# A change to a kernel

A Trainium2 kernel in raw Bass. Each change is traced through the code before it is run; then its result is given, and at the end why.

## The inputs

From the reference program:

~~~python
kernel_name = 'mk_sandwich_d2_jaxref_r8_c09c84'
~~~

The reference program's inputs, by name, type and shape:

~~~text
L0_attn_x: float32 [16, 512, 128]
L0_attn_w_qkv: float32 [3072, 128]
L0_attn_w_out: float32 [128, 1024]
L0_ffn_centroids: float32 [8, 128]
L0_ffn_ln_g: float32 [128]
L0_ffn_ln_b: float32 [128]
L0_ffn_w1: float32 [8, 128, 512]
L0_ffn_b1: float32 [8, 512]
L0_ffn_w2: float32 [8, 512, 128]
L0_ffn_b2: float32 [8, 128]
L1_attn_Wqkv: float32 [128, 384]
L1_attn_bqkv: float32 [384]
L1_attn_Wout: float32 [128, 128]
L1_attn_bout: float32 [128]
L1_ffn_W1: float32 [128, 512]
L1_ffn_b1: float32 [512]
L1_ffn_quantum_phases: float32 [512]
L1_ffn_quantum_weights_real: float32 [512]
L1_ffn_quantum_weights_imag: float32 [512]
L1_ffn_W2: float32 [512, 128]
L1_ffn_b2: float32 [128]
~~~

## The kernel

This version passes the check below. Parts that the changes do not touch are left out, as marked.

~~~python
from collections import namedtuple
from contextlib import ExitStack
import numpy as np
import concourse.bass as bass
from concourse import mybir
F32 = mybir.dt.float32
F32R = mybir.dt.float32r
BF16 = mybir.dt.bfloat16
I32 = mybir.dt.int32
ALU = mybir.AluOpType
ACT = mybir.ActivationFunctionType
AX_X = mybir.AxisListType.X
# ... lines 13 to 16 left out
def l0_attention(nc, x_in, w_l0, wo_l0, rope_l0, masks_q, masks_k, ident_in, x1, mean, comb1):
    NB, T, C = x_in.shape
    NT = T // 128
    HD = 64
    PAIRS = wo_l0.shape[1]
# ... lines 22 to 25 left out
    QD = 32
# ... lines 27 to 30 left out
    x_v = x_in.rearrange("b (t p) c -> b p t c", p=128)
    with ExitStack() as ctx:
        def sb(name, shape, dt=F32):
            return ctx.enter_context(nc.sbuf_tensor("a_" + name, shape, dt))
        def ps(name, shape):
            return ctx.enter_context(nc.psum_tensor("a_" + name, shape, F32))
        def sem(name):
            return ctx.enter_context(nc.semaphore("a_" + name))
# ... lines 39 to 44 left out
        ident = sb("ident", [128, 128])
        identb = sb("identb", [128, 128], BF16)
        ones = sb("ones", [128, QD])
        xpre = sb("xpre", [128, NT, C])
        xres = sb("xres", [128, NT, C])
        turn = sb("turn", [128, T])
# ... lines 51 to 71 left out
        comb = sb("comb", [128, NT])
# ... lines 73 to 83 left out
        loaded = sem("loaded")
# ... lines 85 to 124 left out
        NLOADS = 4
# ... lines 126 to 144 left out
        def use_of(b, k, s, what, left):
            u = uses.index((what, s))
            last = left + s <= PAIRS
# ... lines 148 to 155 left out
        def program(engine, step):
            many = 10 * PAIRS
# ... lines 158 to 170 left out
        def _(sp):
            sp.dma_start(xpre[:], x_v[0]).then_inc(xpre_in, 16)
            sp.dma_start(ident[:], ident_in).then_inc(ident_loaded, 16)
            sp.dma_start(w_whole, w_l0).then_inc(w_loaded, 16)
            sp.dma_start(rope[:], rope_l0).then_inc(loaded, 16)
            sp.dma_start(mq[:], masks_q).then_inc(loaded, 16)
            sp.dma_start(mk[:], masks_k).then_inc(loaded, 16)
            sp.dma_start(wo_sb[:], wo_l0).then_inc(loaded, 16)
            sp.wait_ge(proj_done, 1)
            sp.dma_start(xpre[:], x_v[1]).then_inc(xpre_in, 16)
            sp.dma_start(xres[:], x_v[0]).then_inc(xres_in, 16)
            def step(b, k, s, before, left):
# ... lines 183 to 189 left out
                if due(s, LOAD_X, before, left):
# ... lines 191 to 194 left out
                    sp.dma_start(xpre[:], x_v[e]).then_inc(xpre_in, 16)
                if due(s, LOAD_RES, before, left) and before >= LOAD_RES + PAIRS:
                    e = batch_of(b, s, LOAD_RES)
                    sp.wait_ge(x1_ready, e)
                    sp.dma_start(xres[:], x_v[e]).then_inc(xres_in, 16)
            program(sp, step)
        @block.gpsimd
        def _(pool):
            nc.gpsimd.memset(neg_half[:], -0.5).then_inc(const_set, 1)
            nc.gpsimd.memset(ones[:], 1.0).then_inc(const_set, 1)
            for k in range(2):
                nc.gpsimd.memset(kB[k][:, 0:WIN], 0.0).then_inc(const_set, 1)
            def factors(b):
                pool.wait_ge(stats1, b + 1)
                nc.gpsimd.tensor_tensor(comb[:], ve[:], neg_half[:], ALU.pow).then_inc(comb_ready, 1)
            def sum_factors(b):
                pool.wait_ge(sum_stats, b + 1)
                nc.gpsimd.tensor_tensor(comb1[:, bass.ds(NT * b, NT)], ve3[:], neg_half[:], ALU.pow).then_inc(sum_step, 1)
# ... lines 213 to 217 left out
            pool.wait_ge(loaded, 16 * NLOADS)
            def step(b, k, s, before, left):
                n = PAIRS * b + s
                if alive(0, before, left):
                    pool.wait_ge(swapped[s % 2], 64 * (PAIRS // 2 * b + s // 2 + 1))
                    for side in range(2):
                        nc.gpsimd.tensor_tensor(other[s % 2][:, side, :], other[s % 2][:, side, :], rope[:, 1, :],
                                                ALU.mult).then_inc(rope2_done, 1)
# ... lines 226 to 239 left out
        def _(act):
# ... lines 241 to 252 left out
            nc.scalar.copy(identb[:], ident[:]).then_inc(identb_ready, 1)
# ... lines 254 to 308 left out
        def _(dve):
            def statistics(b):
# ... lines 311 to 320 left out
                nc.vector.tensor_scalar(ve[:], mv1[:, :, 1], 1.0 + 1e-6, 1e-11, ALU.mult, ALU.add).then_inc(stats1, 1)
# ... lines 322 to 327 left out
            def turned_low(b, k):
                dve.wait_ge(xnT_hi_ready, b + 1)
                nc.vector.tensor_tensor(xnT_lo[k][:], turn[:], xnT_hi[k][:], ALU.subtract).then_inc(xnT_ready, 1)
# ... lines 331 to 334 left out
            nc.vector.tensor_tensor(w_lo[:], w_whole, w_hi[:], ALU.subtract).then_inc(w_ready, 1)
            dve.wait_ge(loaded, 16 * NLOADS)
# ... lines 337 to 348 left out
            def output(b):
# ... lines 350 to 356 left out
                nc.vector.tensor_tensor(x1[:, bass.ds(NT * b, NT), :], ysb[:], xres[:], ALU.add).then_inc(x1_ready, 1)
            def sum_statistics(b):
# ... lines 359 to 372 left out
                nc.vector.tensor_scalar(ve3[:], mv3[:, :, 1], 1.0 + 1e-5, 1e-10, ALU.mult, ALU.add).then_inc(sum_stats, 1)
            def step(b, k, s, before, left):
                n = PAIRS * b + s
                if alive(0, before, left):
                    if before >= 4:
                        dve.wait_ge(st_done, 2 * (n - 3))
                    for side, (what, dst) in enumerate((("q", qT[s % 4]), ("k", kT[s % 4]))):
                        use, bank, _ = use_of(b, k, s, what, left)
                        dve.wait_ge(copied, use + 1)
                        nc.vector.tensor_tensor(dst[:], proj[bank][:, 0:T], rope[:, 0, :], ALU.mult).then_inc(rope_done, 1)
                if due(s, LOW_X, before, left):
                    turned_low(batch_of(b, s, LOW_X), 1 - k)
                if s % 2 == 1 and alive(LAG_REST, before, left):
                    quad, _ = quad_of(b, s, LAG_REST)
                    dve.wait_ge(av_done, 2 * quad + 2)
                    nc.vector.tensor_tensor(oT[:, 2 * ((s - LAG_REST) // 2 % 2) + 1, :], o_ps[:, 0:T], rden[:],
                                            ALU.mult).then_inc(norm_done, 1)
# ... lines 390 to 414 left out
                if s % 2 == 0 and alive(LAG_HEAD, before, left):
# ... lines 416 to 418 left out
                    nc.vector.tensor_tensor(oT[:, 2 * ((s - LAG_HEAD) // 2 % 2), :], o_ps[:, 0:T], rden[:],
                                            ALU.mult).then_inc(norm_done, 1)
            program(dve, step)
        @block.tensor
        def _(pe):
# ... lines 424 to 461 left out
            pe.wait_ge(loaded, 16 * NLOADS)
# ... lines 463 to 520 left out
            def sums(k_p):
                for t in range(NT):
                    for i in range(4):
                        ins = nc.tensor.matmul(o_ps[QD * i:QD * (i + 1), 128 * t:128 * t + widths[t]], ones[:],
# ... lines 525 to 536 left out
            def step(b, k, s, before, left):
# ... lines 538 to 574 left out
                    pe.wait_ge(exp_done, 8 * quad + 8)
                    if before >= LAG_SUM + 2:
                        pe.wait_ge(norm_done, 2 * quad)
                    sums(chunk % 2)
                if s % 2 == 0 and alive(LAG_HEAD, before, left):
                    quad, chunk = quad_of(b, s, LAG_HEAD)
                    pe.wait_ge(rden_done, quad + 1)
                    if chunk == 0:
                        use, _, _ = use_of(b if s >= LAG_HEAD else b - 1, k, V_FIRST - 1, "v", left + s - V_FIRST + 1)
# ... lines 584 to 596 stand in the diff
        def ps(name, shape):
            return ctx.enter_context(nc.psum_tensor("b_" + name, shape, F32))
        def sem(name):
            return ctx.enter_context(nc.semaphore("b_" + name))
        cent = sb("cent", [128, E])
        gamma = sb("gamma", [128, 1])
        beta = sb("beta", [128, 1])
# ... lines 604 to 609 stand in the diff
        sign = sb("sign", [128, E, TILES], I32)
        key = sb("key", [128, E, TILES], I32)
        half_i = sb("half_i", [128, E, TILES], I32)
        half_j = sb("half_j", [128, E, TILES], I32)
        hi1 = sb("hi1", [128, E, TILES])
        lo1 = sb("lo1", [128, E, TILES])
        free = sb("free", [128, TILES])
        place = sb("place", [128, TILES])
        a1 = sb("a1", [128, TILES])
# ... lines 619 to 629 left out
        first = sb("first", [128, TIES])
# ... lines 631 to 642 left out
        all_ps = ps("all", [128, 512])
        loaded = sem("loaded")
        zz_ready = sem("zz_ready")
        zz_turned = sem("zz_turned")
        nT_ready = sem("nT_ready")
        sc_done = sem("sc_done")
        sc_kept = sem("sc_kept")
        chain = sem("chain")
        cnt_ready = sem("cnt_ready")
# ... lines 652 to 660 stand in the diff
            for m in range(4):
                one(m, m % 2)
            with engine.Fori(2, GROUPS // 2) as i:
                for k in range(2):
                    one(2 * i + k, k)
        def at_least(m, n):
            return not isinstance(m, int) or m >= n
        block = ctx.enter_context(nc.Block())
        @block.sync
        def _(sp):
            sp.dma_start(cent[:], cent_t).then_inc(loaded, 16)
            sp.dma_start(gamma[:], ln_g).then_inc(loaded, 16)
            sp.dma_start(beta[:], ln_b).then_inc(loaded, 16)
# ... lines 674 to 686 stand in the diff
            def one(m, k):
                act.wait_ge(zz_turned, m + 1)
                if at_least(m, 2):
                    act.wait_ge(sc_done, m - 1)
                nc.scalar.activation(nT[k][:], tp[k][:], ACT.Identity, bias=beta[:], scale=gamma[:]).then_inc(nT_ready, 1)
            groups(act, one)
        @block.tensor
        def _(pe):
            pe.wait_ge(loaded, 16 * NLOADS)
            def scores(m, k):
# ... lines 697 to 699 left out
                for t in range(G4):
                    ins = nc.tensor.matmul(sp_ps[k][:, t * E:(t + 1) * E], nT[k][:, t * 128:(t + 1) * 128], cent[:],
                                           start=True, stop=True)
                ins.then_inc(sc_done, 1)
            def one(m, k):
                pe.wait_ge(zz_ready, m + 1)
                if at_least(m, 2):
                    pe.wait_ge(nT_ready, m - 1)
                for t in range(G4):
                    ins = nc.tensor.transpose(tp[k][:, t * 128:(t + 1) * 128], zz[k][:, t, :], ident[:])
                ins.then_inc(zz_turned, 1)
                if at_least(m, 1):
                    scores(m - 1, 1 - k)
            groups(pe, one)
            scores(GROUPS - 1, 1)
            def ranks(flags, n):
                pe.wait_ge(tied_ready, n)
                nc.tensor.matmul(pre_ps[:, 0:TILES], before[:], flags[:], start=True, stop=True)
                nc.tensor.matmul(all_ps[:, 0:TILES], ones[:], flags[:], start=True, stop=True).then_inc(rank_ready, 1)
            with pe.Fori(0, E - 1) as e:
                for n in range(CNT):
                    pe.wait_ge(cnt_ready, CNT * e + n + 1)
                    nc.tensor.matmul(tot[:, 0:TIES], ones[:], count[:], start=True, stop=True).then_inc(tot_ready, 1)
                ranks(tied, 2 * e + 1)
                ranks(taken, 2 * e + 2)
            ranks(taken, 2 * (E - 1) + 1)
        @block.vector
        def _(dve):
# ... lines 728 to 733 left out
            nc.vector.memset(free[:], 1.0)
            nc.vector.memset(place[:], 0.0)
# ... lines 736 to 741 left out
            for k in range(TIES):
                nc.vector.memset(first[:, k:k + 1], float((k + 1) * 4 ** (DIGITS - 1) + 1))
            def kept(m, k):
                dve.wait_ge(sc_done, m + 1)
                nc.vector.tensor_copy(score[:, :, bass.ds(m * G4, G4)],
                                      sp_ps[k][:, 0:G4 * E].rearrange("p (t e) -> p e t", e=E)).then_inc(sc_kept, 1)
            def one(m, k):
                if at_least(m, 2):
                    dve.wait_ge(zz_turned, m - 1)
                for u in range(G4):
                    t = m * G4 + u
                    ins = nc.vector.tensor_scalar(zz[k][:, u, :], x1[:, t, :], mean[:, bass.ds(t, 1)],
                                                  comb[:, bass.ds(t, 1)], ALU.subtract, ALU.mult)
                ins.then_inc(zz_ready, 1)
                if at_least(m, 2):
                    kept(m - 2, k)
# ... lines 758 to 769 left out
            def expert(e, last):
# ... lines 771 to 780 left out
                def search(values, needed, thr):
                    nc.vector.memset(thr[:], 1.0)
                    link(nc.vector.tensor_copy(tries[:], first[:]))
                    for d in reversed(range(DIGITS)):
# ... lines 785 to 794 left out
                        if d:
                            ins = nc.vector.scalar_tensor_tensor(tries[:], digit[:].to_broadcast([128, TIES]),
                                                                 float(4 ** d), tries_base[:], ALU.mult, ALU.add)
                            step[0] += 2
                            ins.then_inc(chain, 1)
                            nc.vector.scalar_tensor_tensor(thr[:], digit[:], float(4 ** d), thr[:],
                                                           ALU.mult, ALU.add).then_inc(chain, 1)
                            dve.wait_ge(chain, PER * e + done + step[0] - 1)
                        else:
                            link(nc.vector.scalar_tensor_tensor(thr[:], digit[:], 1.0, thr[:], ALU.mult, ALU.add))
                def ranked(flags_done, n):
                    flags_done.then_inc(tied_ready, 1)
                    dve.wait_ge(rank_ready, n)
                    link(nc.vector.tensor_tensor_scan(run[:], one_col[:], all_ps[:, 0:TILES], 0.0, ALU.mult, ALU.add))
                    link(nc.vector.tensor_tensor(run[:], run[:], all_ps[:, 0:TILES], ALU.subtract))
                    link(nc.vector.tensor_tensor(rank[:], run[:], pre_ps[:, 0:TILES], ALU.add))
                if last:
                    ins = nc.vector.tensor_copy(taken[:], free[:])
                    ranked(ins, 2 * e + 1)
                else:
                    link(nc.vector.tensor_tensor(a1[:], hi1[:, e, :], free[:], ALU.mult))
# ... lines 816 to 819 left out
                    link(nc.vector.tensor_tensor(need[1][:], need[0][:], tot[:, 0:1], ALU.subtract))
                    link(nc.vector.tensor_tensor(b1[:], eq[:], lo1[:, e, :], ALU.mult))
# ... lines 822 to 824 left out
                    nc.vector.tensor_tensor(need[2][:], need[1][:], tot[:, 0:1], ALU.subtract)
                    ins = nc.vector.tensor_scalar(tied[:], b1[:], thr[1][:], None, ALU.is_equal)
                    ranked(ins, 2 * e + 1)
                    link(nc.vector.scalar_tensor_tensor(eq[:], rank[:], need[2][:], tied[:], ALU.is_lt, ALU.mult))
                    link(nc.vector.tensor_tensor(above[:], above[:], above2[:], ALU.add))
                    link(nc.vector.tensor_tensor(eq[:], eq[:], above[:], ALU.add))
                    ins = nc.vector.tensor_copy(taken[:], eq[:])
                    ranked(ins, 2 * e + 2)
                link(nc.vector.scalar_tensor_tensor(run[:], rank[:], base[:], taken[:], ALU.add, ALU.mult))
                nc.vector.tensor_tensor(place[:], place[:], run[:], ALU.add)
                nc.vector.tensor_tensor(free[:], free[:], taken[:], ALU.subtract)
# ... lines 836 to 847 stand in the diff
    NF = F // 128
# ... lines 849 to 854 stand in the diff
        def sb(name, shape, dt=F32):
            return ctx.enter_context(nc.sbuf_tensor("c_" + name + "_", shape, dt))
        def ps(name, shape):
            return ctx.enter_context(nc.psum_tensor("c_" + name + "_", shape, F32))
        def sem(name):
            return ctx.enter_context(nc.semaphore("c_" + name))
        gamma = sb("gamma", [128, 1])
        beta = sb("beta", [128, 1])
        ident = sb("ident", [128, 128])
# ... lines 864 to 867 left out
        xs = [sb(f"xs_{k}", [128, NT, C]) for k in range(U)]
# ... lines 869 to 871 left out
        comb = [sb(f"comb_{k}", [128, NT]) for k in range(U)]
# ... lines 873 to 877 left out
        hT = [sb(f"hT_{k}", [128, CH]) for k in range(2)]
        gT = [sb(f"gT_{k}", [128, NF, CH]) for k in range(2)]
        yT = sb("yT", [128, CH])
# ... lines 881 to 887 left out
        in_ps = [ps(f"in_{k}", [128, CH]) for k in range(2)]
        h_ps = [ps(f"h_{k}", [128, CH]) for k in range(2)]
        y_ps = [ps(f"y_{k}", [128, CH]) for k in range(2)]
        back_ps = [ps(f"back_{k}", [128, CH]) for k in range(2)]
        loaded = sem("loaded")
        w_in = [sem(f"w_in{k}") for k in range(2)]
        xs_in = [sem(f"xs_in{k}") for k in range(U)]
# ... lines 895 to 912 left out
        def chunks(engine, one):
            for u in range(U):
                one(0, u, u == 0, False)
            with engine.Fori(1, TURNS - 1) as i:
                for u in range(U):
                    one(i, u, False, False)
            for u in range(U):
                one(TURNS - 1, u, False, True)
        block = ctx.enter_context(nc.Block())
        @block.sync
        def _(sp):
            def weights(e, k):
                sp.dma_start(w1[k][:], w1_d[e]).then_inc(w_in[k], 16)
# ... lines 926 to 941 stand in the diff
                        sp.wait_ge(yT_ready, c + 1)
                        weights(2 * (i + 1) + u // 2, u // 2)
                    sp.wait_ge(x2_ready, c + 1)
# ... lines 945 to 953 stand in the diff
        def _(pool):
            nc.gpsimd.memset(neg_half[:], -0.5).then_inc(const_set, 1)
            pool.wait_ge(const_set, 1)
            def factors(c, k):
                pool.wait_ge(stats, c + 1)
                nc.gpsimd.tensor_tensor(comb[k][:], vb[:], neg_half[:], ALU.pow).then_inc(comb_ready, 1)
                nc.gpsimd.tensor_tensor(rstd[k][:], va[:], neg_half[:], ALU.pow).then_inc(rstd_ready, 1)
# ... lines 961 to 975 stand in the diff
            def turn_in(c, k):
                act.wait_ge(turned, c + 1)
                nc.scalar.activation(hT[k % 2][:], in_ps[k % 2][:], ACT.Identity, bias=beta[:],
                                     scale=gamma[:]).then_inc(hT_ready, 1)
            act.wait_ge(loaded, 16 * 3)
            turn_in(0, 0)
            def second(c, u):
                act.wait_ge(y_done, c + 1)
                nc.scalar.activation(yT[:], y_ps[u % 2][:], ACT.Identity, bias=b2[u // 2][:]).then_inc(yT_ready, 1)
            def one(i, u, first, last):
                c = U * i + u
                w = u // 2
                if u % 2 == 0:
                    act.wait_ge(w_in[w], 64 * (i + 1))
                for f in range(NF):
                    act.wait_ge(h_done, NF * c + f + 1)
                    nc.scalar.activation(gT[u % 2][:, f, :], h_ps[f % 2][:], ACT.Gelu_apprx_tanh,
                                         bias=b1[w][:, f:f + 1]).then_inc(gelu_done, 1)
                    if f == 1 and not first:
                        second(c - 1, (u - 1) % U)
                    if f == 2 and not (last and u == U - 1):
                        turn_in(c + 1, u + 1)
            chunks(act, one)
            second(U * TURNS - 1, U - 1)
        @block.vector
        def _(dve):
            def statistics(c, i, k):
                dve.wait_ge(xs_in[k], 16 * (i + 1))
                for t in range(NT):
                    last = nc.vector.bn_stats(st[k % 2][:, t, :], xs[k][:, t, :])
                last.then_inc(stat_step, 1)
                dve.wait_ge(stat_step, 3 * c + 1)
                nc.vector.memset(mark[:], 0.0)
                for t in range(NT):
                    last = nc.vector.bn_aggr(mv[k][:, t, :], st[k % 2][:, t, :])
                last.then_inc(stat_step, 1)
# ... lines 1012 to 1016 left out
                nc.vector.scalar_tensor_tensor(vb[:], va[:], 1e-5, mv[k][:, :, 1], ALU.mult, ALU.add).then_inc(stats, 1)
            def normalised(c, k):
                dve.wait_ge(comb_ready, c + 1)
                for t in range(NT):
                    last = nc.vector.tensor_scalar(zz[k % 2][:, t, :], xs[k][:, t, :], mv[k][:, t, 0:1],
                                                   comb[k][:, t:t + 1], ALU.subtract, ALU.mult)
                last.then_inc(zz_ready, 1)
            def plain(c, k):
                dve.wait_ge(rstd_ready, c + 1)
                for t in range(NT):
                    nc.vector.tensor_scalar(z[k][:, t, :], xs[k][:, t, :], mv[k][:, t, 0:1],
                                            rstd[k][:, t:t + 1], ALU.subtract, ALU.mult)
# ... lines 1029 to 1056 left out
            def one(i, u, first, last):
                c = U * i + u
                if not first:
                    output_statistics(c - 1, (u - 1) % U)
                if not (last and u >= U - 2):
                    statistics(c + 2, i + (u + 2) // U, (u + 2) % U)
                if not first:
                    output(c - 1, (u - 1) % U)
                if not (last and u >= U - 2):
                    dve.wait_ge(turned, c + 1)
                    normalised(c + 2, (u + 2) % U)
                if not (last and u == U - 1):
                    plain(c + 1, (u + 1) % U)
# ... lines 1070 to 1073 left out
        def _(pe):
            def turn_in(c, k):
                pe.wait_ge(zz_ready, c + 1)
                for t in range(NT):
                    last = nc.tensor.transpose(in_ps[k % 2][:, t * 128:(t + 1) * 128], zz[k % 2][:, t, :], ident[:])
                last.then_inc(turned, 1)
            pe.wait_ge(loaded, 16 * 3)
# ... lines 1081 to 1095 left out
            def one(i, u, first, last):
                c = U * i + u
                w = u // 2
                if u % 2 == 0:
                    pe.wait_ge(w_in[w], 64 * (i + 1))
                pe.wait_ge(hT_ready, c + 1)
                for f in range(NF):
                    if f >= 2 or not first:
                        pe.wait_ge(gelu_done, NF * c + f - 1)
                    nc.tensor.matmul(h_ps[f % 2][:], w1[w][:, f * 128:(f + 1) * 128], hT[u % 2][:],
                                     start=True, stop=True).then_inc(h_done, 1)
                    if f == 1 and not first:
                        second(c - 1, (u - 1) % U)
                    if f == 2 and not first:
                        turn_back(c - 1, (u - 1) % U)
                    if f == 2 and not (last and u == U - 1):
                        turn_in(c + 1, u + 1)
# ... lines 1113 to 1115 left out
def l1_attention(nc, x, pos, sorted_rows, mean, rstd, wqk_d, wv_d, bqk_d, bv_d, wo_d, bo_d, rope_d, ident_in):
    _, TILES, C = x.shape
    NT = 4
    T = NT * 128
# ... lines 1120 to 1122 left out
    HP = H // 2
# ... lines 1124 to 1149 left out
    with ExitStack() as ctx:
        def sb(name, shape, dt=F32):
            return ctx.enter_context(nc.sbuf_tensor("d_" + name + "_", shape, dt))
        def ps(name, shape):
            return ctx.enter_context(nc.psum_tensor("d_" + name + "_", shape, F32))
        def sem(name):
            return ctx.enter_context(nc.semaphore("d_" + name))
# ... lines 1157 to 1159 left out
        ones = sb("ones", [2 * HP, T], BF16)
# ... lines 1161 to 1164 left out
        ident = sb("ident", [128, 128])
# ... lines 1166 to 1170 left out
        part = [sb(f"part{k}", [128, 3, T], BF16) for k in range(2)]
# ... lines 1172 to 1202 left out
        loaded = sem("loaded")
# ... lines 1204 to 1239 left out
        NLOADS = 8
# ... lines 1241 to 1283 left out
        S_EACH, S_COUNT_EACH, T_EACH = STEPS + len(FOR_DVE), 2 * STEPS + len(FOR_DVE), 2 * STEPS + len(FOR_ACT)
# ... lines 1285 to 1302 left out
        def _(sp):
            for dst, src in ((ident, ident_in), (wqk, wqk_d), (bqk, bqk_d), (rope, rope_d), (wv, wv_d),
                             (wo, wo_d), (bv, bv_d.to_broadcast([128, C])), (bo, bo_d.to_broadcast([128, C]))):
                sp.dma_start(dst[:], src).then_inc(loaded, 16)
            sp.wait_ge(const_set, 8)
            for k in range(2):
                sp.dma_start(ks[k][SHIFT:SHIFT + 65:64, :, :], ones[:]).then_inc(stack_set, 16)
            def stack(e, side, p, slots):
# ... lines 1311 to 1315 left out
                for slot in slots:
                    for a in range(2):
                        row = 64 * a + HD * slot
                        sp.dma_start(dst[row:row + HD, :, :],
                                     part[side][64 * a:64 * a + 64, p, :]).then_inc(stacked[e.k], 16)
# ... lines 1321 to 1337 left out
        def _(pool):
            def gather(group, tiles):
                for t in tiles:
                    pool.indirect_dma_start(out=x[:, t, :], out_offset=None, in_=sorted_rows,
                                            in_offset=bass.IndirectOffsetOnAxis(ap=pos[:, t:t + 1], axis=0)
# ... lines 1343 to 1348 left out
            nc.gpsimd.memset(ones[:], 1.0).then_inc(const_set, 1)
# ... lines 1350 to 1352 left out
            def rope_product(e, c):
                pool.wait_ge(t_read, t_done_by(f"q{c}", e))
                nc.gpsimd.tensor_tensor(prod[:, c, :], prod[:, c, :], rope[:, c, :], ALU.mult).then_inc(roped, 1)
# ... lines 1356 to 1370 left out
            def rests(e, side):
                pool.wait_ge(part1, 2 * e.n + side + 1)
                nc.gpsimd.tensor_tensor(rest[side][:], whole[side][:], part[side][:, 0, :],
                                        ALU.subtract).then_inc(rest_ready, 1)
            def third_parts(e, side):
                pool.wait_ge(part2, 2 * e.n + side + 1)
                nc.gpsimd.tensor_tensor(part[side][:, 2, :], rest[side][:], part[side][:, 1, :],
                                        ALU.subtract).then_inc(part3, 1)
# ... lines 1379 to 1427 left out
        def _(act):
            act.wait_ge(loaded, 16 * NLOADS)
# ... lines 1430 to 1438 left out
            def read(what, e):
                first = isinstance(e.n, int) and e.n < 1
# ... lines 1441 to 1461 left out
            def step(turn, n):
# ... lines 1463 to 1477 left out
                for side in range(2):
                    e = of(turn, n, FIRST_PART[side])
                    if e is not None:
# ... lines 1481 to 1483 left out
                        nc.scalar.copy(part[side][:, 0, :], whole[side][:]).then_inc(part1, 1)
                    e = of(turn, n, SECOND_PART[side])
                    if e is not None:
                        act.wait_ge(rest_ready, 2 * e.n + side + 1)
                        nc.scalar.copy(part[side][:, 1, :], rest[side][:]).then_inc(part2, 1)
            turns(act, step)
        @block.vector
        def _(dve):
# ... lines 1492 to 1525 left out
            def quotients(e, g):
# ... lines 1527 to 1534 left out
                nc.vector.tensor_tensor(quot[:, :, cols].rearrange("p t (h d) -> p t h d", d=HD), got[:, :, :, 0:HD],
                                        rden[:].rearrange("p t (h o) -> p t h o", o=1).to_broadcast([128, NT, GH, HD]),
                                        ALU.mult).then_inc(s_read, 1)
# ... lines 1538 to 1612 left out
            dve.wait_ge(loaded, 16 * NLOADS)
# ... lines 1614 to 1616 left out
        def _(pe):
            def s_room(what, e):
                place = counted(s_place, S_EACH, what, e)
                if not (isinstance(place, int) and place < 2):
                    pe.wait_ge(s_read, place - 1)
            def t_room(what, e):
                place = counted(t_place, T_EACH, what, e)
                if not (isinstance(place, int) and place < 3):
                    pe.wait_ge(t_read, place - 2)
# ... lines 1626 to 1726 left out
            pe.wait_ge(loaded, 16 * NLOADS)
# ... lines 1728 to 1730 left out
def l1_ffn(nc, x, mean, rstd, w1_d, b1_d, phase_d, real_d, imag_d, w2_d, b2_d, ident_in, out):
    _, TILES, C = x.shape
    NT = 4
    CH = NT * 128
    NCH = TILES // NT
    F = w1_d.shape[1]
    NF = F // 128
    U = 2
    TURNS = NCH // U
# ... lines 1740 to 1747 left out
    with ExitStack() as ctx:
        def sb(name, shape, dt=F32):
            return ctx.enter_context(nc.sbuf_tensor("e_" + name + "_", shape, dt))
        def ps(name, shape):
            return ctx.enter_context(nc.psum_tensor("e_" + name + "_", shape, F32))
        def sem(name):
            return ctx.enter_context(nc.semaphore("e_" + name))
# ... lines 1755 to 1762 left out
        ident = sb("ident", [128, 128])
# ... lines 1764 to 1794 left out
        loaded = sem("loaded")
# ... lines 1796 to 1799 left out
        factors = sem("factors")
# ... lines 1801 to 1817 left out
        NLOADS = 8
        def chunks(engine, one):
            for c in range(2 * U):
                one(c, c // U, c % U, c, NCH - c)
            with engine.Fori(2, TURNS - 1) as i:
                for u in range(U):
                    one(U * i + u, i, u, NCH, NCH)
            for u in range(U):
                one(NCH - U + u, TURNS - 1, u, NCH, U - u)
        block = ctx.enter_context(nc.Block())
        @block.sync
        def _(sp):
            for dst, src in ((ident, ident_in), (w1, w1_d), (phase, phase_d), (b1, b1_d), (real, real_d), (imag, imag_d),
                             (b2, b2_d), (w2, w2_d.rearrange("(f p) c -> p f c", p=128))):
                sp.dma_start(dst[:], src).then_inc(loaded, 16)
# ... lines 1833 to 1837 left out
            for u in range(U):
                sp.wait_ge(stored[u], 16 * TURNS)
        @block.gpsimd
        def _(pool):
# ... lines 1842 to 1844 left out
            def scaling(c, k):
# ... lines 1846 to 1850 left out
                nc.gpsimd.tensor_tensor(shift2[k][:], nm2[:], rstd2[k][:], ALU.mult).then_inc(rstd2_step, 1)
            def sums(c, k, stores):
# ... lines 1853 to 1855 left out
                nc.gpsimd.tensor_tensor(xo[k][:], yn[k][:], x[:, bass.ds(NT * c, NT), :], ALU.add).then_inc(x_ready, 1)
            def one(c, turn, k, before, left):
                if before >= 1:
                    scaling(c - 1, 1 - k)
                if before >= 2:
                    sums(c - 2, k, turn - 1 if before >= 2 * U else None)
# ... lines 1862 to 1866 left out
        def _(act):
# ... lines 1868 to 1882 left out
            act.wait_ge(factors, 1)
# ... lines 1884 to 1895 left out
            def one(c, turn, k, before, left):
                for f in range(NF):
                    angle(c, f)
                    if f >= 1:
                        sin(c, f - 1)
                    elif before >= 1:
                        sin(c - 1, NF - 1)
                    if f >= 2:
                        relu(c, k, f - 2)
                    elif before >= 1:
                        relu(c - 1, 1 - k, NF + f - 2)
                    if f == 1 and before >= 2:
                        rows(c - 2, k)
                    if f == 2 and left > 1:
                        turn_in(c + 1, 1 - k)
# ... lines 1911 to 1917 left out
        def _(dve):
# ... lines 1919 to 1933 left out
            dve.wait_ge(loaded, 16 * NLOADS)
# ... lines 1935 to 1944 left out
            nc.vector.tensor_tensor(quarter[:], quarter[:], whole[:], ALU.subtract).then_inc(angles, 1)
# ... lines 1946 to 1950 left out
            nc.vector.scalar_tensor_tensor(offset[:], b1[:], 0.1 * INV, theta[:], ALU.mult, ALU.add).then_inc(factors, 1)
            dve.wait_ge(factors, 1)
# ... lines 1953 to 1967 left out
            def fraction(c, f):
                k = f % 2
                dve.wait_ge(turns_ready, NF * c + f + 1)
                nc.vector.tensor_scalar(near[k][:], turns[f][:], MAGIC, MAGIC, ALU.add,
                                        ALU.subtract).then_inc(near_ready, 1)
                dve.wait_ge(near_ready, NF * c + f + 1)
                nc.vector.tensor_tensor(frac[k][:], turns[f][:], near[k][:], ALU.subtract).then_inc(frac_ready, 1)
            def combine(c, f):
# ... lines 1976 to 1978 left out
                nc.vector.scalar_tensor_tensor(pre[f % 2][:], sn[f % 2][:], gain[:, f:f + 1], h_ps[f][:],
                                               ALU.mult, ALU.add).then_inc(pre_ready, 1)
            def one(c, turn, k, before, left):
                for f in range(NF):
                    fraction(c, f)
                    if f >= 1:
                        combine(c, f - 1)
                    elif before >= 1:
                        combine(c - 1, NF - 1)
                    if f == 1 and left > U:
                        normalised(c + U, k)
                    if f == NF - 1 and before >= 1:
                        statistics(c - 1, 1 - k)
            chunks(dve, one)
# ... lines 1993 to 1995 left out
        def _(pe):
            def turn_in(c, k):
# ... lines 1998 to 2000 left out
                for t in range(NT):
                    ins = nc.tensor.transpose(in_ps[:, t * 128:(t + 1) * 128], zz[k][:, t, :], ident[:])
                ins.then_inc(turned, 1)
            pe.wait_ge(loaded, 16 * NLOADS)
# ... lines 2005 to 2024 left out
            def one(c, turn, k, before, left):
                for f in range(NF):
                    hidden(c, k, f)
                    if f >= LAG_Y:
                        second(c, k, f - LAG_Y)
                    elif before >= 1:
                        second(c - 1, 1 - k, NF + f - LAG_Y)
                    if f == 1 and left > 1:
                        turn_in(c + 1, 1 - k)
            chunks(pe, one)
            for f in range(NF - LAG_Y, NF):
# ... lines 2036 to 2053 stand in the diff
               a["ident"], out)
def l0_constants(T, head_dim, window):
    half = head_dim // 2
    inv_freq = np.float32(1.0) / np.power(np.float32(10000.0), np.arange(0, head_dim, 2, dtype=np.float32) / np.float32(head_dim))
    freqs = np.outer(np.arange(T, dtype=np.float32), inv_freq.astype(np.float32))
    cos, sin = np.cos(freqs).T, np.sin(freqs).T
    rope = np.stack([np.concatenate([cos, cos] * 2), np.concatenate([-sin, sin] * 2)], axis=1).astype(np.float32)
    tiles, part, band = T // 128, 64, 64 + window
    half = np.arange(2)[None, None, :, None, None]
    row = np.arange(part)[None, :, None, None, None]
    tile = np.arange(tiles)[None, None, None, :, None]
    col = np.arange(band)[None, None, None, None, :] + np.zeros((2, 1, 1, 1, 1), np.int64)
    key = 128 * tile + part * half - window + col
    seen_q = (row <= col) & (col <= row + window) & (key >= 0)
    masks_q = np.where(seen_q, 0.0, MASKED).astype(np.float32).reshape(128, 2, tiles * band)
    ahead = col - row + 0 * key
    seen_k = (ahead >= 0) & (ahead <= window)
    masks_k = np.where(seen_k, 0.0, MASKED).astype(np.float32).reshape(128, 2, tiles * band)
    return np.ascontiguousarray(rope), masks_q, masks_k
def l1_constants(T, heads, head_dim):
    inv_freq = np.float32(1.0) / np.power(np.float32(10000.0), np.arange(0, head_dim, 2, dtype=np.float32) / np.float32(head_dim))
    freqs = np.outer(np.arange(T, dtype=np.float32), inv_freq.astype(np.float32))
    cos, sin = np.cos(freqs).T, np.sin(freqs).T
    cos2 = np.tile(np.repeat(np.concatenate([cos, cos]), heads // 2, axis=0), (2, 1))
    sin2 = np.tile(np.repeat(np.concatenate([-sin, sin]), heads // 2, axis=0), (2, 1))
    scale = head_dim ** -0.5
    return np.stack([cos2 * scale, sin2 * scale, cos2, sin2], axis=1).astype(np.float32)
def by_dimension(w, heads, head_dim, swapped):
    w = w.reshape(*w.shape[:-1], heads // 2, 2, head_dim)
    if swapped:
        w = np.roll(w, head_dim // 2, axis=-1)
    return np.moveaxis(w, -3, -1).reshape(*w.shape[:-3], heads * head_dim)
def l1_weights(wqkv, bqkv, heads):
    c = wqkv.shape[0]
# ... lines 2088 to 2090 left out
    w = np.stack([by_dimension(a, heads, d, s) for a in (q, k) for s in (False, True)], axis=1)
    b = np.stack([by_dimension(a, heads, d, s) for a in (bq, bk) for s in (False, True)], axis=1)
    return w, b, v, bv.reshape(1, c)
def kernel(L0_attn_x, L0_attn_w_qkv, L0_attn_w_out, L0_ffn_centroids, L0_ffn_ln_g, L0_ffn_ln_b, L0_ffn_w1, L0_ffn_b1,
# ... lines 2095 to 2101 left out
    def give(name, array):
        array = np.ascontiguousarray(array)
        arrays[name] = array
        a[name] = nc.dram_tensor(name, array.shape, mybir.dt.from_np(array.dtype), kind="ExternalInput").ap()
    def columns(v):
        return np.asarray(v).reshape(-1, 128).T
    x = np.asarray(L0_attn_x)
    B, T, C = x.shape
    bf = ml_dtypes.bfloat16
    give("x", x)
# ... lines 2112 to 2117 stand in the diff
    give("l0_rope", rope)
    give("l0_masks_q", masks_q.astype(bf))
    give("l0_masks_k", masks_k.astype(bf))
    E, _, F = np.asarray(L0_ffn_w1).shape
    give("centroids", np.asarray(L0_ffn_centroids).T)
    give("ln_g", columns(L0_ffn_ln_g))
    give("ln_b", columns(L0_ffn_ln_b))
    give("e_w1", np.asarray(L0_ffn_w1))
    give("e_b1", np.asarray(L0_ffn_b1).reshape(E, F // 128, 128).transpose(0, 2, 1))
    give("e_w2", np.asarray(L0_ffn_w2))
    give("e_b2", np.asarray(L0_ffn_b2).reshape(E, C, 1))
    wqk, bqk, wv, bv = l1_weights(np.asarray(L1_attn_Wqkv), np.asarray(L1_attn_bqkv), L1_HEADS)
    give("l1_wqk", wqk)
    give("l1_bqk", bqk)
    give("l1_wv", wv)
    give("l1_bv", bv)
    give("l1_wo", np.asarray(L1_attn_Wout))
    give("l1_bo", np.asarray(L1_attn_bout).reshape(1, C))
    give("l1_rope", l1_constants(T, L1_HEADS, C // L1_HEADS))
    give("f_w1", np.asarray(L1_ffn_W1))
    give("f_b1", columns(L1_ffn_b1))
    give("f_phase", columns(L1_ffn_quantum_phases))
    give("f_real", columns(L1_ffn_quantum_weights_real))
    give("f_imag", columns(L1_ffn_quantum_weights_imag))
    give("f_w2", np.asarray(L1_ffn_W2))
    give("f_b2", np.tile(np.asarray(L1_ffn_b2), 4).reshape(1, 4, C))
    out = nc.dram_tensor("out_0_dram", x.shape, F32, kind="ExternalOutput").ap()
    program(nc, a, out.rearrange("b t c -> (b t) c"), B, T, C)
    return _run(nc, [arrays], core_ids=[0]).results[0]["out_0_dram"]
~~~

## The check

Each version is built for the chip and then run in the instruction-level simulator with its race detector on. The run must end, and the outputs must be finite and agree with the reference within bounds. A version can fail by a data race, a semaphore race, a deadlock, NaN or inf, wrong values, a read of memory that it has not written, or a refusal by the build. The simulator fills memory that was never written with NaN and refuses most reads of bytes that still belong to an earlier tile.

## Change 1, to the kernel above

~~~diff
--- before.py
+++ after.py
@@ -584,13 +584,14 @@
                         pe.wait_ge(copied, use + 1)
                     weighted_values(chunk, k if s >= LAG_HEAD else 1 - k, chunk % 2, 0)
             program(pe, step)
-def routing(nc, x1, pos, mean, comb, cent_t, ln_g, ln_b, ident_in, ones_in, before_in, sorted_x):
+def routing(nc, x1, pos, pos_parts, placed, mean, comb, cent_t, ln_g, ln_b, ident_in, ones_in, before_in, spare_in, sorted_x):
     _, TILES, C = x1.shape
     E = cent_t.shape[1]
     CAP = TILES * 128 // E
     G4 = 4
     DIGITS = 8
     TIES = 3
+    EARLY = E // 2
     with ExitStack() as ctx:
         def sb(name, shape, dt=F32):
             return ctx.enter_context(nc.sbuf_tensor("b_" + name, shape, dt))
@@ -604,6 +605,9 @@
         ident = sb("ident", [128, 128])
         ones = sb("ones", [128, 128], BF16)
         before = sb("before", [128, 128], BF16)
+        spare = sb("spare", [128, TILES])
+        away = sb("away", [128, TILES])
+        part = sb("part", [128, TILES])
         zz = [sb(f"zz{k}", [128, G4, C]) for k in range(2)]
         nT = [sb(f"nT{k}", [128, G4 * 128]) for k in range(2)]
         score = sb("score", [128, E, TILES])
@@ -652,9 +656,9 @@
         tot_ready = sem("tot_ready")
         tied_ready = sem("tied_ready")
         rank_ready = sem("rank_ready")
-        pos_ready = sem("pos_ready")
-        scattered = sem("scattered")
-        NLOADS = 6
+        early_ready = sem("early_ready")
+        part_step = sem("part_step")
+        NLOADS = 7
         CNT = 2 * DIGITS + 2
         GROUPS = TILES // G4
         def groups(engine, one):
@@ -674,13 +678,14 @@
             sp.dma_start(ident[:], ident_in).then_inc(loaded, 16)
             sp.dma_start(ones[:], ones_in).then_inc(loaded, 16)
             sp.dma_start(before[:], before_in).then_inc(loaded, 16)
+            sp.dma_start(spare[:], spare_in).then_inc(loaded, 16)
         @block.gpsimd
         def _(pool):
-            pool.wait_ge(pos_ready, 1)
+            pool.wait_ge(early_ready, 1)
             for t in range(TILES):
-                pool.indirect_dma_start(out=sorted_x, out_offset=bass.IndirectOffsetOnAxis(ap=pos[:, t:t + 1], axis=0),
-                                        in_=x1[:, t, :], in_offset=None).then_inc(scattered, 16)
-            pool.wait_ge(scattered, 16 * TILES)
+                pool.indirect_dma_start(out=sorted_x,
+                                        out_offset=bass.IndirectOffsetOnAxis(ap=pos_parts[0][:, t:t + 1], axis=0),
+                                        in_=x1[:, t, :], in_offset=None).then_inc(placed[0], 16)
         @block.scalar
         def _(act):
             act.wait_ge(loaded, 16 * NLOADS)
@@ -836,12 +841,25 @@
                 link(nc.vector.tensor_scalar(base[:], base[:], float(CAP), None, ALU.add))
                 assert last or (step[0] == PER and totals[0] == CNT)
             PER = 6 * DIGITS + 14
-            with dve.Fori(0, E - 1) as e:
+            def part_link(n, ins):
+                ins.then_inc(part_step, 1)
+                dve.wait_ge(part_step, n)
+            with dve.Fori(0, EARLY) as e:
+                expert(e, False)
+            dve.wait_ge(loaded, 16 * NLOADS)
+            part_link(1, nc.vector.tensor_tensor(away[:], free[:], spare[:], ALU.mult))
+            part_link(2, nc.vector.tensor_tensor(part[:], place[:], away[:], ALU.add))
+            nc.vector.tensor_copy(pos_parts[0][:], part[:]).then_inc(early_ready, 1)
+            with dve.Fori(EARLY, E - 1) as e:
                 expert(e, False)
             expert(E - 1, True)
-            nc.vector.tensor_copy(pos[:], place[:]).then_inc(pos_ready, 1)
-def expert_ffn(nc, sorted_x, w1_d, b1_d, w2_d, b2_d, ln_g, ln_b, ident_in, sorted_out):
-    N, C = sorted_x.shape
+            nc.vector.tensor_copy(pos[:], place[:])
+            part_link(3, nc.vector.tensor_tensor(away[:], place[:], spare[:], ALU.add))
+            part_link(4, nc.vector.tensor_tensor(part[:], away[:], part[:], ALU.subtract))
+            nc.vector.tensor_copy(pos_parts[1][:], part[:])
+def expert_ffn(nc, x1, late_pos, placed, sorted_x, w1_d, b1_d, w2_d, b2_d, ln_g, ln_b, ident_in, sorted_out):
+    _, TILES, C = x1.shape
+    N = TILES * 128
     E, _, F = w1_d.shape
     CH = 512
     NT = CH // 128
@@ -849,6 +867,8 @@
     U = 4
     TURNS = N // CH // U
     assert N // E == 2 * CH
+    assert TURNS == 4
+    EARLY_CHUNKS = N // CH // 2
     x_v = sorted_x.rearrange("(n p t) c -> n p t c", p=128, t=NT)
     o_v = sorted_out.rearrange("(n p t) c -> n p t c", p=128, t=NT)
     with ExitStack() as ctx:
@@ -926,16 +946,15 @@
                 sp.dma_start(w2[k][:], w2_d[e].rearrange("(f p) c -> p f c", p=128)).then_inc(w_in[k], 16)
                 sp.dma_start(b1[k][:], b1_d[e]).then_inc(w_in[k], 16)
                 sp.dma_start(b2[k][:], b2_d[e]).then_inc(w_in[k], 16)
-            sp.dma_start(xs[0][:], x_v[0]).then_inc(xs_in[0], 16)
-            sp.dma_start(xs[1][:], x_v[1]).then_inc(xs_in[1], 16)
             sp.dma_start(gamma[:], ln_g).then_inc(loaded, 16)
             sp.dma_start(beta[:], ln_b).then_inc(loaded, 16)
             sp.dma_start(ident[:], ident_in).then_inc(loaded, 16)
             weights(0, 0)
-            for u in range(2, U):
+            weights(1, 1)
+            sp.wait_ge(placed[0], 16 * TILES)
+            for u in range(U):
                 sp.dma_start(xs[u][:], x_v[u]).then_inc(xs_in[u], 16)
-            weights(1, 1)
-            def turn(i, last):
+            def turn(i, last, first_late=False):
                 for u in range(U):
                     c = U * i + u
                     if u % 2 and not last:
@@ -945,9 +964,12 @@
                     sp.dma_start(o_v[c], xs[u][:]).then_inc(stored, 16)
                     if not last:
                         sp.wait_ge(stored, 16 * (c + 1))
+                        if first_late and u == 0:
+                            sp.wait_ge(placed[1], 16 * TILES)
                         sp.dma_start(xs[u][:], x_v[c + U]).then_inc(xs_in[u], 16)
-            with sp.Fori(0, TURNS - 1) as i:
-                turn(i, False)
+            turn(0, False)
+            turn(1, False, True)
+            turn(2, False)
             turn(TURNS - 1, True)
             sp.wait_ge(stored, 16 * U * TURNS)
         @block.gpsimd
@@ -961,15 +983,23 @@
             def factor_of_output(c):
                 pool.wait_ge(var2_ready, c + 1)
                 nc.gpsimd.tensor_tensor(rstd2[:], ve2[:], neg_half[:], ALU.pow).then_inc(rstd2_ready, 1)
+            def late(first, many):
+                for t in range(first, first + many):
+                    pool.indirect_dma_start(out=sorted_x,
+                                            out_offset=bass.IndirectOffsetOnAxis(ap=late_pos[:, t:t + 1], axis=0),
+                                            in_=x1[:, t, :], in_offset=None).then_inc(placed[1], 16)
+            SHARE = TILES // EARLY_CHUNKS
+            late(0, SHARE)
             factors(0, 0)
             factors(1, 1)
-            def one(i, u, first, last):
-                c = U * i + u
-                if not first:
+            for c in range(U * TURNS):
+                many = SHARE // 2 if c < EARLY_CHUNKS - 1 else 0
+                if c:
                     factor_of_output(c - 1)
-                if not (last and u >= U - 2):
-                    factors(c + 2, (u + 2) % U)
-            chunks(pool, one)
+                late(SHARE * (c + 1), many)
+                if c + 2 < U * TURNS:
+                    factors(c + 2, (c + 2) % U)
+                late(SHARE * (c + 1) + many, many)
             factor_of_output(U * TURNS - 1)
         @block.scalar
         def _(act):
@@ -2036,18 +2066,21 @@
                 second(NCH - 1, 1, f)
 def program(nc, a, out, B, T, C):
     TILES = B * T // 128
-    sorted_x = nc.dram_tensor("sorted_x", (B * T, C), F32).ap()
+    sorted_x = nc.dram_tensor("sorted_x", (2 * B * T, C), F32).ap()
     sorted_x2 = nc.dram_tensor("sorted_x2", (B * T, C), F32).ap()
     with ExitStack() as ctx:
         x = ctx.enter_context(nc.sbuf_tensor("x_tokens", [128, TILES, C], F32))
         pos = ctx.enter_context(nc.sbuf_tensor("pos", [128, TILES], I32))
+        pos_parts = [ctx.enter_context(nc.sbuf_tensor(f"pos_part{k}", [128, TILES], I32)) for k in range(2)]
+        placed = [ctx.enter_context(nc.semaphore(f"placed{k}")) for k in range(2)]
         mean = ctx.enter_context(nc.sbuf_tensor("mean", [128, TILES], F32))
         comb = ctx.enter_context(nc.sbuf_tensor("comb", [128, TILES], F32))
         rstd = ctx.enter_context(nc.sbuf_tensor("rstd", [128, TILES], F32))
         l0_attention(nc, a["x"], a["l0_w"], a["l0_wo"], a["l0_rope"], a["l0_masks_q"], a["l0_masks_k"], a["ident"], x,
                      mean, comb)
-        routing(nc, x, pos, mean, comb, a["centroids"], a["ln_g"], a["ln_b"], a["ident"], a["ones"], a["before"], sorted_x)
-        expert_ffn(nc, sorted_x, a["e_w1"], a["e_b1"], a["e_w2"], a["e_b2"], a["ln_g"], a["ln_b"], a["ident"], sorted_x2)
+        routing(nc, x, pos, pos_parts, placed, mean, comb, a["centroids"], a["ln_g"], a["ln_b"], a["ident"], a["ones"],
+                a["before"], a["spare"], sorted_x)
+        expert_ffn(nc, x, pos_parts[1], placed, sorted_x, a["e_w1"], a["e_b1"], a["e_w2"], a["e_b2"], a["ln_g"], a["ln_b"], a["ident"], sorted_x2)
         l1_attention(nc, x, pos, sorted_x2, mean, rstd, a["l1_wqk"], a["l1_wv"], a["l1_bqk"], a["l1_bv"], a["l1_wo"], a["l1_bo"],
                      a["l1_rope"], a["ident"])
         l1_ffn(nc, x, mean, rstd, a["f_w1"], a["f_b1"], a["f_phase"], a["f_real"], a["f_imag"], a["f_w2"], a["f_b2"],
@@ -2112,6 +2145,7 @@
     give("ident", np.eye(128, dtype=np.float32))
     give("ones", np.ones((128, 128), bf))
     give("before", np.triu(np.ones((128, 128)), 1).astype(bf))
+    give("spare", (B * T + np.arange(B * T)).reshape(-1, 128).T.astype(np.float32))
     give("l0_w", np.asarray(L0_attn_w_qkv).T)
     give("l0_wo", np.asarray(L0_attn_w_out).reshape(C, -1, 4, 2, 32).transpose(2, 4, 1, 3, 0).reshape(128, -1, C))
     rope, masks_q, masks_k = l0_constants(T, L0_HEAD, L0_WINDOW)
~~~

### Trace

1. Hunks in order.
   - Routing signature: gains `pos_parts`, `placed`, `spare_in`, and `EARLY = E // 2`.
   - SBUF: `spare`, `away`, `part`, each [128, TILES] F32.
   - Semaphores: `pos_ready` and `scattered` go, `early_ready` and `part_step` come, `NLOADS` goes 6 to 7.
   - Routing sync: one more load, `spare`, on `loaded`.
   - Routing gpsimd: waits `early_ready`, scatters by `pos_parts[0]` on `placed[0]`, drops the final wait.
   - Routing vector: expert loop split at `EARLY`; computes `pos_parts[0]`, later `pos` and `pos_parts[1]`.
   - `expert_ffn`: takes `x1`, `late_pos`, `placed`; asserts `TURNS == 4`; sets `EARLY_CHUNKS`.
   - Its sync: loads of `xs` wait on `placed[0]`; turns unrolled, with a wait on `placed[1]` in turn 1.
   - Its gpsimd: late scatters on `placed[1]` interleaved with `factors` and `factor_of_output`, unrolled.
   - `program`/`kernel`: `sorted_x` doubled, two I32 position tensors, two semaphores, the `spare` input.

2. Sizes. `assert TURNS == 4`, with CH = 512 and U = 4, gives N = 8192 and TILES = 64. `assert N // E == 2 * CH` gives E = 8, EARLY = 4. CAP = 1024, so experts 0 to 3 fill rows 0 to 4095, which are chunks 0 to 7. EARLY_CHUNKS = 16 // 2 = 8. These agree.

3. Are the position formulas right? `away = free * spare` and `part = place + away`: a token taken early (free 0) gets its place, another (place 0, free 1) gets 8192 + its index. After the last expert, `away = place + spare`, then minus `part`: an early token gets its spare row, a late token its place. All sums stay below 2^24, so fp32 holds them exactly. Spare rows are distinct per token, and a token uses its spare row in only one of the two scatters. No two writes name one row. Rows stop at 16383, inside the doubled `sorted_x`.

4. Vector dependencies for the parts. `free` and `place` are updated before `link(...base...)`, whose wait covers a later instruction of the same FIFO engine. `dve.wait_ge(loaded, 16 * NLOADS)` = 112 covers the seven loads before `spare` is read. `part_link` 1 and 2 wait after each producer, so `part` is complete before the copy; `early_ready` rides on that copy. For the final part, links 3 and 4 do likewise, and `place` is complete after the last expert's base link. The in-place rewrite of `part` follows the copy that read it by several waited Vector instructions. These dependencies are covered.

5. Does splitting the loop upset counters? The values use `e` directly: `PER * e`, `CNT * e + n + 1`, `2 * e + 1`. The second loop starts at e = 4, so the counts continue, and the PE loop from 0 to 6 still pairs with them. Where `step` and `totals` are set up is left out; the printed assert would catch a stale count.

6. The removed wait `pool.wait_ge(scattered, 16 * TILES)`. Its role moves to `sp.wait_ge(placed[0], 16 * TILES)` = 1024, ahead of every `xs` load. `x1`, `pos_parts[0]` and `sorted_x` outlive both functions. `x_v` now has 32 chunks, of which 0 to 15 are read. Early chunks read rows below 4096, which late scatters never name.

7. Late scatter count. `SHARE = 64 // 8 = 8`. `late(0, 8)` issues tiles 0 to 7. For c = 0 to 6, `many = 4`: tiles 8(c+1) to 8(c+1)+3 come before `factors(c + 2)`, and the next four after it. c = 0 covers 8 to 15, c = 3 covers 32 to 39, c = 6 covers 56 to 63. In all 64 tiles, so `placed[1]` can total 1024. From c = 7 on, `many = 0`.

8. Which load waits for that total? In `turn(1, False, True)`, u = 0, c = 4: after `stored` reaches 80, `sp.wait_ge(placed[1], 16 * TILES)`, then the load of `x_v[8]` into `xs[0]`, bringing `xs_in[0]` to 48 (chunks 0, 4, 8). The target chunk is right: 8 is the first late one.

9. Can pool issue all 64 without chunk 8? Trip c = 6 on pool, in order: `factor_of_output(5)`; `late(56, 4)`; since 6 + 2 < 16, `factors(8, 0)`; then `late(60, 4)`.
   - `factor_of_output(5)` waits `var2_ready` 6, from chunk 5, loaded in turn 0 by sp. Reachable.
   - `factors(8, 0)` waits `pool.wait_ge(stats, 9)`.
   - `stats` is raised once at the end of `statistics(c, i, k)` on Vector. The ninth raise is `statistics(8, 2, 0)`, called from `one(1, 2)` since c + 2 = 8 and i + (u + 2) // 4 = 2. It begins with `dve.wait_ge(xs_in[0], 16 * 3)` = 48.
   - `xs_in[0]` reaches 48 only by the load of step 8, which sp issues after `placed[1]` is 1024.
   - Before `late(60, 4)`, at most 60 tiles have been issued: 960.
   The cycle is pool to Vector to sync to pool.

10. Could anything break this cycle? `placed[1]` is raised only by `late`, 16 per scatter. The `xs` loads stand only in the printed sync code. Part of `statistics` is left out, but its first wait and the `stats` increment are printed. Trip c = 5 is harmless: `factors(7)` needs chunk 7, loaded in turn 0, u = 3. So c = 6 is the only blocked trip, and it is reached on every schedule.

11. Remaining places. SBUF growth is five tensors of 256 bytes per partition, small. Issue operands match the previous scatter's form. The unrolled sync and pool loops use the same counts as `chunks`. No earlier ordering fault appears in the printed lines.

12. Weighing. The position arithmetic and early scatter hold. The last four late scatters stand behind a wait for chunk 8's statistics, while chunk 8's load waits for all 64 scatters. That is certain and independent of timing, so the forecast is a hang in the expert stage, with pool on `stats` at 9, Vector on `xs_in[0]` at 48 and sync on `placed[1]` at 1024.

Verdict before the run: it deadlocks (chance of passing: 3 in 100).

### Result

The version deadlocked.

~~~text
DeadlockException: Deadlock detected!
simulate(): machine quiescent with 20 timeline(s) still parked — deadlock:
  core 0 I-11064: parked on SemWait { wait: SyncWait { sync_type: semaphore, id: 101, ant_name: Some("placed1"), wait_mode: sem_ge_imm, wait_value: Some(1024), wait_reg: None }, receive_overhead_ns: 0 }
  core 0 I-11343: parked on SemWait { wait: SyncWait { sync_type: semaphore, id: 165, ant_name: Some("c_stats"), wait_mode: sem_ge_imm, wait_value: Some(9), wait_reg: None }, receive_overhead_ns: 35 }
  core 0 I-11557: parked on SemWait { wait: SyncWait { sync_type: semaphore, id: 169, ant_name: Some("c_turned"), wait_mode: sem_ge_reg, wait_value: None, wait_reg: Some("Activation_tmp_11554") }, receive_overhead_ns: 8 }
  core 0 I-12033: parked on SemWait { wait: SyncWait { sync_type: semaphore, id: 159, ant_name: Some("c_xs_in0"), wait_mode: sem_ge_reg, wait_value: None, wait_reg: Some("DVE_tmp_12030") }, receive_overhead_ns: 7 }
  core 0 I-12643: parked on SemWait { wait: SyncWait { sync_type: semaphore, id: 168, ant_name: Some("c_zz_ready"), wait_mode: sem_ge_reg, wait_value: None, wait_reg: Some("PE_tmp_12640") }, receive_overhead_ns: 29 }
[cut]
~~~

## Trying a fix

Step 9 found this fault. `placed1` at 1024 is sync's parked wait, `c_stats` at 9 is pool's inside `factors(8, 0)`, and `c_xs_in0` is Vector's. A repair must issue `late(60, 4)` before `factors(8, 0)`. Reordering pool keeps both the early start and sync's needed wait.

~~~diff
--- before.py
+++ after.py
@@ -994,5 +994,5 @@
             factors(1, 1)
             for c in range(U * TURNS):
-                many = SHARE // 2 if c < EARLY_CHUNKS - 1 else 0
+                many = SHARE if c < EARLY_CHUNKS - 1 else 0
                 if c:
                     factor_of_output(c - 1)
@@ -1000,5 +1000,4 @@
                 if c + 2 < U * TURNS:
                     factors(c + 2, (c + 2) % U)
-                late(SHARE * (c + 1) + many, many)
             factor_of_output(U * TURNS - 1)
         @block.scalar
~~~

Each trip now issues its eight tiles before `factors(c + 2)`, so c = 6 issues tiles 56 to 63 after `factor_of_output(5)`, which needs only chunks loaded in turn 0. The total stays 8 + 7 * 8 = 64 scatters, or 1024. Vector calls `output_statistics(5)` before `statistics(8)`, so no new cycle is visible. The remaining risk is a race hidden behind the hang, such as late scatters beside early reads of `sorted_x`; disjoint rows make that less likely. Chance of passing: 85 in 100.

The patched version passed the check.

The run confirms that the hang is gone with all 64 late scatters issued ahead of `factors(8, 0)`; it was not run on a chip. The patch cures the fault and keeps the early start. It gives up the split of each share around `factors(c + 2)`: that call now follows four more scatters in trips 0 to 6. The forecast's claim that `factor_of_output(5)` can finish rests on left-out lines that raise `var2_ready`.

## Why change 1 failed

The rule comes from the code: the work that satisfies a wait must not itself depend, through program order and other waits on any engine, on anything that comes after that wait. Before the change the routing stage issued every scatter and waited for all of them, so no wait of the expert stage stood among them.

A chip would hang too (not run): the Trainium skill's page on debugging hangs names unsatisfiable semaphore waits as a usual cause.

The trace in hindsight. Steps 8 and 9 decided it and hold: pool, Vector and sync are parked where they were placed. Step 2 took N = 8192 from floor divisions, which alone leave some room; the printed wait value 1024 = 16 * TILES settles 64 tiles. Step 5 rested on left-out lines for `step` and `totals`; the build's completion shows that the printed assert held. The position arithmetic of step 3 and the ordering in steps 4 and 6 are untouched by the repair, and the patched version carries them through the check.

To carry over. When one engine's in-order program interleaves DMA issues with waits, and another engine waits for all of those DMAs before a load, count the issues that stand ahead of the first wait that depends on that load. The total must be complete by then, not one half-share later.
